# A change to a kernel

A Trainium2 kernel in Tile for eight cores. Each change is traced through the code before it is run; then its result is given, and at the end why.

## The inputs

From the reference program:

~~~python
kernel_name = 'mk_seq_postln_d1_jaxref_r8_c66989'
~~~

The reference program's inputs, by name, type and shape, before any split over the cores:

~~~text
L0_attn_x: bfloat16 [2, 1024, 128]
L0_attn_qkv_w: bfloat16 [384, 128]
L0_attn_qkv_b: bfloat16 [384]
L0_attn_out_w: bfloat16 [128, 128]
L0_attn_out_b: bfloat16 [128]
L0_ffn_ln1_weight: bfloat16 [128]
L0_ffn_ln1_bias: bfloat16 [128]
L0_ffn_ln2_weight: bfloat16 [128]
L0_ffn_ln2_bias: bfloat16 [128]
L0_ffn_qkv_weight: bfloat16 [256, 128]
L0_ffn_proj_weight: bfloat16 [128, 128]
L0_ffn_router_weight: bfloat16 [128, 8]
L0_ffn_moe_w1: bfloat16 [8, 128, 512]
L0_ffn_moe_w2: bfloat16 [8, 512, 128]
~~~

## The kernel

This version passes the check below.

~~~python
import numpy as np
import ml_dtypes
import concourse.bass as bass
import concourse.tile as tile
from concourse import mybir
from concourse.kernels.custom_comms.mesh import tile_mesh_allgather_device
F32 = mybir.dt.float32
BF16 = mybir.dt.bfloat16
ACTF = mybir.ActivationFunctionType
OP = mybir.AluOpType
AX = mybir.AxisListType
GROUPS = [list(range(8))]
EPS = 1e-5
CAP = 640.0
def input_shard_spec():
    return {}
def _tables():
    bf = ml_dtypes.bfloat16
    slopes = 0.5 ** np.arange(16, dtype=np.float64)
    idx = np.arange(128)
    eye = np.eye(128)
    upper = (idx[:, None] < idx[None, :]).astype(np.float64)
    center = eye - 1.0 / 128.0
    sq = np.concatenate([eye, upper, np.ones((128, 128)), center], axis=1).astype(bf)
    dec = np.exp(-slopes[None, :, None] * np.abs(idx[:, None, None] - idx[None, None, :]))
    dec = dec.reshape(128, 2048).astype(bf)
    fq = np.stack([np.exp(-slopes[None, :] * (128 - idx[:, None])), np.exp(-slopes[None, :] * idx[:, None])], axis=2)
    mask = (((idx[:, None] % 32) // 8) == np.arange(4)[None, :]) / np.sqrt(8.0)
    stat = np.concatenate([fq.reshape(128, 32), mask], axis=1).astype(np.float32)
    per = np.zeros((8, 128, 224 + 16), np.float32)
    for c in range(8):
        f = np.zeros((128, 7, 16, 2))
        for t in range(1, 8):
            if c + t < 8:
                f[:, t - 1, :, 0] = np.exp(-slopes[None, :] * (128 * (t - 1) + idx[:, None]))
            else:
                f[:, t - 1, :, 1] = np.exp(-slopes[None, :] * (128 * (8 - t) - idx[:, None]))
        per[c, :, :224] = f.reshape(128, 224)
        before = (np.arange(8) < c).astype(np.float32)
        per[c, :, 224:232] = before
        per[c, :, 232:240] = 1.0
    return sq, dec, stat, per
def kernel(tc, ins, outs):
    nc = tc.nc
    out = outs[0]
    ins = {k: v[:] for k, v in ins.items()}
    x = ins["L0_attn_x"]
    sq_np, dec_np, stat_np, per_np = _tables()
    sq_d = nc.inline_tensor(sq_np, name="tab_sq")
    dec_d = nc.inline_tensor(dec_np, name="tab_dec")
    stat_d = nc.inline_tensor(stat_np, name="tab_stat")
    per_d = nc.inline_tensor(per_np, name="tab_per")
    pid = nc.sync.partition_id()
    with (
        nc.allow_non_contiguous_dma("small vectors"),
        nc.allow_low_precision("bf16 matmul operands"),
        tc.sbuf_pool(name="const", bufs=1) as cp,
        tc.sbuf_pool(name="work", bufs=2) as wp,
        tc.sbuf_pool(name="probs", bufs=3) as pp,
        tc.psum_pool(name="ps_s", bufs=2) as ps_s,
        tc.psum_pool(name="ps_a", bufs=1) as ps_a,
        tc.psum_pool(name="ps_m", bufs=3) as ps_m,
    ):
        def ct(shape, dt, name):
            return cp.tile(shape, dt, name=name)
        def mt(shape, dt, name):
            return ps_m.tile(shape, dt, name=name, tag="m")
        qw_n = ct([128, 3, 128], BF16, "qw_n")
        nc.scalar.dma_start(out=qw_n[:], in_=ins["L0_attn_qkv_w"].rearrange("(a p) d -> p a d", p=128))
        sq = ct([128, 512], BF16, "sq")
        nc.scalar.dma_start(out=sq[:], in_=sq_d[:])
        ident, upper, ones, center = (sq[:, i * 128:(i + 1) * 128] for i in range(4))
        xn = []
        for t in range(8):
            xt_ = ct([128, 2, 128], BF16, f"xn{t}")
            off = ((pid + t) % 8) * 128
            nc.sync.dma_start(out=xt_[:], in_=x[:, bass.ds(off, 128), :].rearrange("b p d -> p b d"))
            xn.append(xt_)
        stat = ct([128, 36], F32, "stat")
        nc.gpsimd.dma_start(out=stat[:], in_=stat_d[:])
        rows = ct([8, 128], BF16, "rows")
        nc.gpsimd.memset(rows[:], 0.0)
        qb = ins["L0_attn_qkv_b"].rearrange("(h e d) -> e h d", e=3, d=8)
        nc.gpsimd.dma_start(out=rows[0:1, :].rearrange("p (h d) -> p h d", d=8), in_=qb[0:1])
        nc.gpsimd.dma_start(out=rows[1:2, :].rearrange("p (h d) -> p h d", d=8), in_=qb[2:3])
        for r, nm in enumerate(["L0_ffn_ln1_weight", "L0_ffn_ln1_bias", "L0_ffn_ln2_weight", "L0_ffn_ln2_bias"]):
            nc.gpsimd.dma_start(out=rows[2 + r:3 + r, :], in_=ins[nm].unsqueeze(0))
        orow = ct([1, 128], BF16, "orow")
        nc.gpsimd.dma_start(out=orow[:], in_=ins["L0_attn_out_b"].unsqueeze(0))
        per = ct([128, 240], F32, "per")
        nc.sync.dma_start(out=per[:], in_=per_d[bass.ds(pid, 1)].rearrange("o p f -> (o p) f"))
        dec = ct([128, 2, 1024], BF16, "dec")
        nc.scalar.dma_start(out=dec[:].rearrange("p a f -> p (a f)"), in_=dec_d[:])
        ow_n = ct([128, 128], BF16, "ow_n")
        nc.sync.dma_start(out=ow_n[:], in_=ins["L0_attn_out_w"])
        w2_n = ct([128, 2, 128], BF16, "w2_n")
        nc.sync.dma_start(out=w2_n[:], in_=ins["L0_ffn_qkv_weight"].rearrange("(a p) d -> p a d", p=128))
        pw_n = ct([128, 128], BF16, "pw_n")
        nc.sync.dma_start(out=pw_n[:], in_=ins["L0_ffn_proj_weight"])
        rw_b = ct([128, 8], BF16, "rw_b")
        nc.sync.dma_start(out=rw_b[:], in_=ins["L0_ffn_router_weight"])
        m1 = ct([128, 8, 512], BF16, "m1")
        nc.sync.dma_start(out=m1[:], in_=ins["L0_ffn_moe_w1"].rearrange("e d f -> d e f"))
        m2 = ct([128, 8, 4, 128], BF16, "m2")
        nc.sync.dma_start(out=m2[:], in_=ins["L0_ffn_moe_w2"].rearrange("e (c p) d -> p e c d", p=128))
        fq = stat[:, 0:32].rearrange("p (h s) -> p h s", s=2)
        mask4 = stat[:, 32:36]
        ftab = per[:, 0:224].rearrange("p (t h s) -> p t h s", t=7, h=16)
        mhalf = ct([128, 1], F32, "mhalf")
        nc.gpsimd.memset(mhalf[:], -0.5)
        ps = mt([128, 3, 128], BF16, "ps_qw")
        for a in range(3):
            nc.tensor.transpose(ps[:, a, :], qw_n[:, a, :], ident)
        wT = ct([128, 3, 16, 8], BF16, "wT")
        nc.vector.tensor_copy(wT[:], ps[:].rearrange("p a c -> p (a c)").rearrange("p (h e d) -> p e h d", e=3, d=8))
        wqT, wkT, wvT = (wT[:, i].rearrange("p h d -> p (h d)") for i in range(3))
        psr = mt([128, 8], BF16, "ps_rows")
        nc.tensor.transpose(psr[:], rows[:], ident[0:8, 0:8])
        cols = ct([128, 8], F32, "cols")
        nc.vector.tensor_copy(cols[:], psr[:])
        bq, bv, l1w, l1b, l2w, l2b = (cols[:, i:i + 1] for i in range(6))
        xT = [ct([128, 2, 128], BF16, f"xT{t}") for t in range(8)]
        kT = [ct([128, 2, 128], BF16, f"kT{t}") for t in range(8)]
        qx = [ct([128, 4, 128], BF16, f"qx{b}") for b in range(2)]
        v0 = [ct([128, 16, 9], BF16, f"v0{b}") for b in range(2)]
        vv = [[ct([128, 16, 2, 9], BF16, f"vv{b}_{t}") for t in range(1, 8)] for b in range(2)]
        for b in range(2):
            nc.gpsimd.memset(v0[b][:, :, 8:9], 1.0)
            for t in range(1, 8):
                nc.gpsimd.tensor_copy(vv[b][t - 1][:, :, :, 8:9], ftab[:, t - 1].unsqueeze(3))
        def prep(t):
            p1 = mt([128, 2, 128], BF16, "ps_xt")
            for b in range(2):
                nc.tensor.transpose(p1[:, b, :], xn[t][:, b, :], ident)
            nc.vector.tensor_copy(xT[t][:], p1[:])
            p2 = mt([128, 2, 128], F32, "ps_k")
            nc.tensor.matmul(p2[:].rearrange("p b n -> p (b n)"), wkT, xT[t][:].rearrange("p b n -> p (b n)"), start=True, stop=True)
            nc.vector.tensor_copy(kT[t][:], p2[:])
            if t == 0:
                p3 = mt([128, 2, 128], F32, "ps_q")
                nc.tensor.matmul(p3[:].rearrange("p b n -> p (b n)"), wqT, xT[0][:].rearrange("p b n -> p (b n)"), start=True, stop=True)
                for b in range(2):
                    for s in range(4):
                        nc.vector.tensor_scalar(qx[b][:, s, :], p3[:, b, :], bq, mask4[:, s:s + 1], op0=OP.add, op1=OP.mult)
            p4 = mt([128, 2, 16, 8], F32, "ps_v")
            for b in range(2):
                nc.tensor.matmul(p4[:, b].rearrange("p h d -> p (h d)"), xT[t][:, b, :], wvT, start=True, stop=True)
            for b in range(2):
                if t == 0:
                    nc.vector.tensor_copy(v0[b][:, :, 0:8], p4[:, b])
                else:
                    nc.vector.tensor_tensor(
                        vv[b][t - 1][:, :, :, 0:8],
                        p4[:, b].unsqueeze(2).broadcast_to([128, 16, 2, 8]),
                        ftab[:, t - 1].unsqueeze(3).broadcast_to([128, 16, 2, 8]),
                        op=OP.mult)
        def scores(b, t):
            for g in range(2):
                sp = ps_s.tile([128, 2, 512], F32, name="sp", tag="s")
                for rr in range(2):
                    r = 2 * g + rr
                    nc.tensor.matmul(sp[:, rr, :], kT[t][32 * r:32 * r + 32, b, :],
                                     qx[b][32 * r:32 * r + 32].rearrange("p s n -> p (s n)"), start=True, stop=True)
                pr = pp.tile([128, 8, 128], BF16, name="pr", tag="pr")
                nc.scalar.activation(pr[:].rearrange("p h n -> p (h n)"), sp[:].rearrange("p r n -> p (r n)"), ACTF.Exp)
                if t == 0:
                    pd = wp.tile([128, 8, 128], BF16, name="pd", tag="pd")
                    nc.vector.tensor_mul(pd[:].rearrange("p h n -> p (h n)"), pr[:].rearrange("p h n -> p (h n)"), dec[:, g, :])
                    pr = pd
                for hh in range(8):
                    h = 8 * g + hh
                    if t == 0:
                        nc.tensor.matmul(acc[b][:, h, 18:27], pr[:, hh, :], v0[b][:, h, :], start=(h == 0), stop=(h == 15), skip_group_check=True)
                    else:
                        nc.tensor.matmul(acc[b][:, h, 0:18], pr[:, hh, :], vv[b][t - 1][:, h].rearrange("p s d -> p (s d)"), start=False, stop=(t == 7), skip_group_check=True)
        acc = {}
        def finish_attn(b):
            t1 = wp.tile([128, 16, 2, 9], F32, name="t1", tag="t1")
            nc.vector.tensor_tensor(t1[:], acc[b][:, :, 0:18].rearrange("p h (s d) -> p h s d", s=2),
                                    fq.unsqueeze(3).broadcast_to([128, 16, 2, 9]), op=OP.mult)
            t2 = wp.tile([128, 16, 9], F32, name="t2", tag="t2")
            nc.vector.tensor_add(t2[:], t1[:, :, 0, :], acc[b][:, :, 18:27])
            nc.vector.tensor_add(t2[:], t2[:], t1[:, :, 1, :])
            rc = wp.tile([128, 16, 1], F32, name="rc", tag="rc")
            nc.vector.reciprocal(rc[:], t2[:, :, 8:9])
            o = wp.tile([128, 16, 8], BF16, name="o", tag="o")
            nc.vector.tensor_tensor(o[:], t2[:, :, 0:8], rc[:].broadcast_to([128, 16, 8]), op=OP.mult)
            return o
        def transpose_sb(src, dt, idt, name, evac=None):
            p = mt([128, 128], dt, "ps_" + name)
            nc.tensor.transpose(p[:], src, idt)
            return p
        late = {}
        def late_weights():
            p = mt([128, 4, 128], BF16, "ps_lw")
            nc.tensor.transpose(p[:, 0, :], ow_n[:], ident)
            nc.tensor.transpose(p[:, 1, :], pw_n[:], ident)
            nc.tensor.transpose(p[:, 2, :], w2_n[:, 0, :], ident)
            nc.tensor.transpose(p[:, 3, :], w2_n[:, 1, :], ident)
            lw = ct([128, 4, 128], BF16, "lw")
            nc.vector.tensor_copy(lw[:], p[:])
            late["woT"], late["wpT"] = lw[:, 0, :], lw[:, 1, :]
            w2T = lw[:, 2:4, :].rearrange("p a c -> p (a c)")
            w2s = ct([128, 256], BF16, "w2s")
            nc.vector.tensor_scalar(w2s[:], w2T, l1w, None, op0=OP.mult)
            pc = mt([128, 256], F32, "ps_c")
            nc.tensor.matmul(pc[:], center, w2s[:], start=True, stop=True)
            w2c = ct([128, 256], BF16, "w2c")
            nc.vector.tensor_copy(w2c[:], pc[:])
            late["w2c"] = w2c
            bb = ct([128, 128], BF16, "bb")
            nc.vector.tensor_copy(bb[:], l1b.broadcast_to([128, 128]))
            pb = mt([128, 256], F32, "ps_b")
            nc.tensor.matmul(pb[:], bb[:], w2T, start=True, stop=True)
            b2 = ct([128, 256], F32, "b2")
            nc.vector.tensor_copy(b2[:], pb[:])
            late["b2"] = b2
            bvb = ct([128, 1], BF16, "bvb")
            nc.vector.tensor_copy(bvb[:], bv)
            pt = mt([1, 128], F32, "ps_t")
            nc.tensor.matmul(pt[:], bvb[:], lw[:, 0, :], start=True, stop=True)
            bt = ct([1, 128], BF16, "bt")
            nc.vector.tensor_tensor(bt[:], pt[:], orow[:], op=OP.add)
            late["bt"] = bt
            rwf = ct([128, 8], F32, "rwf")
            nc.vector.tensor_copy(rwf[:], rw_b[:])
            late["rw"] = rwf
            idf = ct([128, 128], F32, "idf")
            nc.vector.tensor_copy(idf[:], ident)
            late["idf"] = idf
        def stats(src, name, two=False):
            st = wp.tile([128, 6], F32, name="st", tag="st")
            nc.vector.bn_stats(st[:], src)
            mv = wp.tile([128, 2], F32, name="mv", tag="mv" + name)
            nc.vector.bn_aggr(mv[:], st[:])
            n = 2 if two else 1
            ve = wp.tile([128, n], F32, name="ve", tag="ve" + name)
            if two:
                nc.vector.tensor_scalar(ve[:, 1:2], mv[:, 1:2], 1.0 + EPS, EPS * EPS, op0=OP.mult, op1=OP.add)
            nc.vector.tensor_scalar(ve[:, 0:1], mv[:, 1:2], EPS, None, op0=OP.add)
            rs = wp.tile([128, n], F32, name="rs", tag="rs" + name)
            nc.gpsimd.tensor_tensor(rs[:], ve[:], mhalf[:].broadcast_to([128, n]), op=OP.pow)
            return mv, rs
        st_ = {0: {}, 1: {}}
        def post_attn(b, o):
            S = st_[b]
            p = transpose_sb(o[:].rearrange("p h d -> p (h d)"), BF16, ident, "oT")
            oT = wp.tile([128, 128], BF16, name="oT", tag="oT")
            nc.vector.tensor_copy(oT[:], p[:])
            xo = xT[0][:, b, :]
            py = mt([128, 128], F32, "ps_y")
            nc.tensor.matmul(py[:], oT[:], late["woT"], start=True, stop=False)
            nc.tensor.matmul(py[:], xo, ident, start=False, stop=False)
            nc.tensor.matmul(py[:], ones[0:1, :], late["bt"][:], start=False, stop=True)
            pyT = mt([128, 128], F32, "ps_yT")
            nc.tensor.matmul(pyT[:], late["woT"], oT[:], start=True, stop=False)
            nc.tensor.matmul(pyT[:], ident, xo, start=False, stop=False)
            nc.tensor.matmul(pyT[:], late["bt"][:], ones[0:1, :], start=False, stop=True)
            yT = wp.tile([128, 128], BF16, name="yT", tag="yT")
            nc.vector.tensor_copy(yT[:], pyT[:])
            mv, rs = stats(py[:], "a", two=True)
            x1 = ct([128, 128], F32, f"x1_{b}")
            nc.vector.tensor_scalar(x1[:], py[:], mv[:, 0:1], rs[:, 0:1], op0=OP.subtract, op1=OP.mult)
            pq = mt([128, 256], F32, "ps_q2")
            nc.tensor.matmul(pq[:], yT[:], late["w2c"][:], start=True, stop=True)
            q2 = ct([128, 8, 4, 8], F32, f"q2_{b}")
            nc.vector.scalar_tensor_tensor(q2[:].rearrange("p g e d -> p (g e d)"), pq[:], rs[:, 1:2], late["b2"][:], op0=OP.mult, op1=OP.add)
            S["x1"], S["q2"] = x1, q2
            o2 = wp.tile([128, 8, 2, 8], BF16, name="o2", tag="o2")
            if b == 0:
                nc.vector.tensor_copy(o2[:], q2[:, :, 3:4, :].broadcast_to([128, 8, 2, 8]))
            else:
                a = st_[0]["q2"]
                dk = wp.tile([128, 8, 1, 8], F32, name="dk", tag="dk")
                nc.vector.tensor_sub(dk[:], q2[:, :, 2:3, :], a[:, :, 2:3, :])
                pr2 = wp.tile([128, 8, 2, 8], F32, name="pr2", tag="pr2")
                nc.vector.tensor_tensor(pr2[:], q2[:, :, 0:2, :], dk[:].broadcast_to([128, 8, 2, 8]), op=OP.mult)
                d = wp.tile([128, 8, 2], F32, name="d", tag="d")
                nc.vector.tensor_reduce(d[:], pr2[:], axis=AX.X, op=OP.add)
                th = wp.tile([128, 8, 2], F32, name="th", tag="th")
                nc.scalar.activation(th[:], d[:], ACTF.Tanh, scale=float(0.5 / np.sqrt(8.0)))
                p1 = wp.tile([128, 8, 2], F32, name="p1", tag="p1")
                nc.vector.tensor_scalar(p1[:], th[:], 0.5, 0.5, op0=OP.mult, op1=OP.add)
                dv = wp.tile([128, 8, 1, 8], F32, name="dv", tag="dv")
                nc.vector.tensor_sub(dv[:], q2[:, :, 3:4, :], a[:, :, 3:4, :])
                tm = wp.tile([128, 8, 2, 8], F32, name="tm", tag="tm")
                nc.vector.tensor_tensor(tm[:], dv[:].broadcast_to([128, 8, 2, 8]), p1[:].unsqueeze(3).broadcast_to([128, 8, 2, 8]), op=OP.mult)
                nc.vector.tensor_tensor(o2[:], tm[:], a[:, :, 3:4, :].broadcast_to([128, 8, 2, 8]), op=OP.add)
            p = transpose_sb(o2[:].rearrange("p g j d -> p (g j d)"), BF16, ident, "o2T")
            o2T = wp.tile([128, 128], BF16, name="o2T", tag="o2T")
            nc.vector.tensor_copy(o2T[:], p[:])
            ph = mt([128, 128], F32, "ps_h")
            nc.tensor.matmul(ph[:], o2T[:], late["wpT"], start=True, stop=True)
            hh = ct([128, 128], F32, f"hh_{b}")
            nc.vector.tensor_add(hh[:], ph[:], x1[:])
            base = ct([128, 128], F32, f"base_{b}")
            nc.gpsimd.tensor_tensor(base[:], hh[:], x1[:], op=OP.add)
            S["base"] = base
            mv, rs = stats(hh[:], "b")
            z = wp.tile([128, 128], F32, name="z", tag="z")
            nc.vector.tensor_scalar(z[:], hh[:], mv[:, 0:1], rs[:, 0:1], op0=OP.subtract, op1=OP.mult)
            p = transpose_sb(z[:], F32, late["idf"][:], "zT")
            x2 = ct([128, 128], BF16, f"x2_{b}")
            nc.vector.tensor_scalar(x2[:], p[:], l2w, l2b, op0=OP.mult, op1=OP.add)
            x2f = wp.tile([128, 128], F32, name="x2f", tag="x2f")
            nc.vector.tensor_scalar(x2f[:], p[:], l2w, l2b, op0=OP.mult, op1=OP.add)
            S["x2"] = x2
            pl = mt([128, 8], F32, "ps_l")
            nc.tensor.matmul(pl[:], x2f[:], late["rw"][:], start=True, stop=True)
            lg = wp.tile([128, 8], F32, name="lg", tag="lg")
            nc.vector.tensor_copy(lg[:], pl[:])
            mx = wp.tile([128, 8], F32, name="mx", tag="mx")
            nc.vector.max(mx[:], lg[:])
            ng = wp.tile([128, 1], F32, name="ng", tag="ng")
            nc.vector.tensor_scalar(ng[:], mx[:, 0:1], mx[:, 1:2], -0.5, op0=OP.add, op1=OP.mult)
            tw = wp.tile([128, 8], F32, name="tw", tag="tw")
            nc.scalar.activation(tw[:], lg[:], ACTF.Tanh, bias=ng[:])
            sel = ct([128, 8], F32, f"sel_{b}")
            nc.vector.tensor_scalar(sel[:], lg[:], mx[:, 1:2], None, op0=OP.is_ge)
            selb = ct([128, 8], BF16, f"selb_{b}")
            nc.vector.tensor_copy(selb[:], sel[:])
            w = ct([128, 8], F32, f"w_{b}")
            nc.vector.tensor_scalar(w[:], tw[:], 0.5, 0.5, op0=OP.mult, op1=OP.add)
            nc.vector.tensor_mul(w[:], w[:], sel[:])
            S["w"] = w
            pc = mt([128, 2, 8], F32, "ps_cnt")
            nc.tensor.matmul(pc[:, 0, :], upper, selb[:], start=True, stop=True)
            nc.tensor.matmul(pc[:, 1, :], ones, selb[:], start=True, stop=True)
            cnt = ct([128, 8], BF16, f"cnt_{b}")
            nc.vector.tensor_copy(cnt[:], pc[:, 1, :])
            pos = ct([128, 8], F32, f"pos_{b}")
            nc.vector.tensor_copy(pos[:], pc[:, 0, :])
            every = ct([128, 8, 8], BF16, f"every_{b}")
            tile_mesh_allgather_device(tc, every[:], cnt[:], "R p f -> S p R f", replica_groups=GROUPS)
            S["pos"], S["every"] = pos, every
        def rank_sum(every, m, name):
            tmp = wp.tile([128, 8, 8], F32, name="rtmp", tag="rtmp")
            nc.vector.tensor_tensor(tmp[:], every[:].rearrange("p r e -> p e r"), m.unsqueeze(1).broadcast_to([128, 8, 8]), op=OP.mult)
            r = wp.tile([128, 8], F32, name=name, tag=name)
            nc.vector.tensor_reduce(r[:], tmp[:], axis=AX.X, op=OP.add)
            return r
        def weights(b):
            S = st_[b]
            pos = S["pos"]
            before, allr = per[:, 224:232], per[:, 232:240]
            r0 = rank_sum(S["every"], before, "r0")
            pf = wp.tile([128, 8], F32, name="pf", tag="pf")
            nc.vector.tensor_add(pf[:], pos[:], r0[:])
            if b == 1:
                r1 = rank_sum(st_[0]["every"], allr, "r1")
                nc.vector.tensor_add(pf[:], pf[:], r1[:])
            wk = ct([128, 8], F32, f"wk_{b}")
            kp = wp.tile([128, 8], F32, name="kp", tag="kp")
            nc.vector.tensor_scalar(kp[:], pf[:], CAP, None, op0=OP.is_lt)
            nc.vector.tensor_mul(wk[:], kp[:], S["w"][:])
            S["wk"] = wk
        fin = ct([128, 2, 128], BF16, "fin")
        def moe(b):
            S = st_[b]
            am = ct([128, 128], F32, f"am_{b}")
            acts = []
            for e2 in range(4):
                g = ps_s.tile([128, 2, 4, 128], F32, name="g", tag="s")
                for j in range(2):
                    for c in range(4):
                        nc.tensor.matmul(g[:, j, c, :], m1[:, 2 * e2 + j, 128 * c:128 * c + 128], S["x2"][:], start=True, stop=True)
                ac = pp.tile([128, 2, 4, 128], BF16, name="ac", tag="ac")
                nc.scalar.activation(ac[:].rearrange("p j c n -> p (j c n)"), g[:].rearrange("p j c n -> p (j c n)"), ACTF.Gelu)
                acts.append(ac)
                p = mt([128, 2, 128], F32, "ps_e")
                for j in range(2):
                    for c in range(4):
                        nc.tensor.matmul(p[:, j, :], ac[:, j, c, :], m2[:, 2 * e2 + j, c, :], start=(c == 0), stop=(c == 3))
                for j in range(2):
                    e = 2 * e2 + j
                    prev = S["base"] if e == 0 else am
                    nc.vector.scalar_tensor_tensor(am[:], p[:, j, :], S["wk"][:, e:e + 1], prev[:], op0=OP.mult, op1=OP.add)
            mv, rs = stats(am[:], "c")
            nc.vector.tensor_scalar(fin[:, b, :], am[:], mv[:, 0:1], rs[:, 0:1], op0=OP.subtract, op1=OP.mult)
        prep(0)
        acc[0] = ps_a.tile([128, 16, 27], F32, name="acc0", tag="acc")
        for t in range(8):
            if t < 7:
                prep(t + 1)
            scores(0, t)
        late_weights()
        o = finish_attn(0)
        acc[1] = ps_a.tile([128, 16, 27], F32, name="acc1", tag="acc")
        post_attn(0, o)
        for t in range(8):
            scores(1, t)
        o = finish_attn(1)
        post_attn(1, o)
        weights(0)
        moe(0)
        weights(1)
        moe(1)
        gat = ct([128, 8, 2, 128], BF16, "gat")
        tile_mesh_allgather_device(tc, gat[:].rearrange("p r s d -> p r (s d)"), fin[:].rearrange("p s d -> p (s d)"), "R p f -> S p R f", replica_groups=GROUPS)
        for b, eng in ((0, nc.sync), (1, nc.scalar)):
            eng.dma_start(out=out[b].rearrange("(r p) d -> p r d", p=128), in_=gat[:, :, b, :])
~~~

## The check

Each version is built for the chip and then run in the instruction-level simulator with its race detector on. The run must end, and the outputs must be finite and agree with the reference within bounds. A version can fail by a data race, a semaphore race, a deadlock, NaN or inf, wrong values, a read of memory that it has not written, or a refusal by the build. The simulator fills memory that was never written with NaN and refuses most reads of bytes that still belong to an earlier tile. Tile gives a tile its slot at its first write; tiles of one tag take their slots in the order in which the code first writes them, while other ready work may be reordered; a deadlock over slots is found when the kernel is built.

## Change 1, to the kernel above

~~~diff
--- before.py
+++ after.py
@@ -14,6 +14,10 @@
 CAP = 640.0
 def input_shard_spec():
     return {}
+def _slots(c):
+    pair = (c & 4) | ((c & 2) ^ 2)
+    quad = (c & 4) ^ 4
+    return [c, c ^ 1, pair, pair + 1, quad, quad + 1, quad + 2, quad + 3]
 def _tables():
     bf = ml_dtypes.bfloat16
     slopes = 0.5 ** np.arange(16, dtype=np.float64)
@@ -21,31 +25,31 @@
     eye = np.eye(128)
     upper = (idx[:, None] < idx[None, :]).astype(np.float64)
     center = eye - 1.0 / 128.0
-    sq = np.concatenate([eye, upper, np.ones((128, 128)), center], axis=1).astype(bf)
+    head = ((idx[:, None] // 8) == np.arange(16)[None, :]).astype(np.float64)
+    first = np.concatenate([eye, head], axis=1).astype(bf)
+    sq = np.concatenate([upper, np.ones((128, 128)), center], axis=1).astype(bf)
     dec = np.exp(-slopes[None, :, None] * np.abs(idx[:, None, None] - idx[None, None, :]))
     dec = dec.reshape(128, 2048).astype(bf)
     fq = np.stack([np.exp(-slopes[None, :] * (128 - idx[:, None])), np.exp(-slopes[None, :] * idx[:, None])], axis=2)
-    mask = (((idx[:, None] % 32) // 8) == np.arange(4)[None, :]) / np.sqrt(8.0)
-    stat = np.concatenate([fq.reshape(128, 32), mask], axis=1).astype(np.float32)
-    per = np.zeros((8, 128, 224 + 16), np.float32)
+    stat = fq.reshape(128, 32).astype(np.float32)
+    per = np.zeros((8, 128, 224 + 8), np.float32)
     for c in range(8):
         f = np.zeros((128, 7, 16, 2))
-        for t in range(1, 8):
-            if c + t < 8:
-                f[:, t - 1, :, 0] = np.exp(-slopes[None, :] * (128 * (t - 1) + idx[:, None]))
+        for t, j in enumerate(_slots(c)[1:]):
+            if j > c:
+                f[:, t, :, 0] = np.exp(-slopes[None, :] * (128 * (j - c - 1) + idx[:, None]))
             else:
-                f[:, t - 1, :, 1] = np.exp(-slopes[None, :] * (128 * (8 - t) - idx[:, None]))
+                f[:, t, :, 1] = np.exp(-slopes[None, :] * (128 * (c - j) - idx[:, None]))
         per[c, :, :224] = f.reshape(128, 224)
-        before = (np.arange(8) < c).astype(np.float32)
-        per[c, :, 224:232] = before
-        per[c, :, 232:240] = 1.0
-    return sq, dec, stat, per
+        per[c, :, 224:232] = (np.arange(8) < c).astype(np.float32)
+    return first, sq, dec, stat, per
 def kernel(tc, ins, outs):
     nc = tc.nc
     out = outs[0]
     ins = {k: v[:] for k, v in ins.items()}
     x = ins["L0_attn_x"]
-    sq_np, dec_np, stat_np, per_np = _tables()
+    first_np, sq_np, dec_np, stat_np, per_np = _tables()
+    first_d = nc.inline_tensor(first_np, name="tab_first")
     sq_d = nc.inline_tensor(sq_np, name="tab_sq")
     dec_d = nc.inline_tensor(dec_np, name="tab_dec")
     stat_d = nc.inline_tensor(stat_np, name="tab_stat")
@@ -56,41 +60,51 @@
         nc.allow_low_precision("bf16 matmul operands"),
         tc.sbuf_pool(name="const", bufs=1) as cp,
         tc.sbuf_pool(name="work", bufs=2) as wp,
-        tc.sbuf_pool(name="probs", bufs=3) as pp,
+        tc.sbuf_pool(name="probs", bufs=4) as pp,
         tc.psum_pool(name="ps_s", bufs=2) as ps_s,
-        tc.psum_pool(name="ps_a", bufs=1) as ps_a,
-        tc.psum_pool(name="ps_m", bufs=3) as ps_m,
+        tc.psum_pool(name="ps_a", bufs=2) as ps_a,
+        tc.psum_pool(name="ps_m", bufs=2) as ps_m,
     ):
         def ct(shape, dt, name):
             return cp.tile(shape, dt, name=name)
         def mt(shape, dt, name):
             return ps_m.tile(shape, dt, name=name, tag="m")
+        first = ct([128, 144], BF16, "first")
+        nc.scalar.dma_start(out=first[:], in_=first_d[:])
+        ident, head = first[:, 0:128], first[:, 128:144]
         qw_n = ct([128, 3, 128], BF16, "qw_n")
         nc.scalar.dma_start(out=qw_n[:], in_=ins["L0_attn_qkv_w"].rearrange("(a p) d -> p a d", p=128))
-        sq = ct([128, 512], BF16, "sq")
-        nc.scalar.dma_start(out=sq[:], in_=sq_d[:])
-        ident, upper, ones, center = (sq[:, i * 128:(i + 1) * 128] for i in range(4))
-        xn = []
-        for t in range(8):
-            xt_ = ct([128, 2, 128], BF16, f"xn{t}")
-            off = ((pid + t) % 8) * 128
-            nc.sync.dma_start(out=xt_[:], in_=x[:, bass.ds(off, 128), :].rearrange("b p d -> p b d"))
-            xn.append(xt_)
-        stat = ct([128, 36], F32, "stat")
+        qbr = ct([1, 16, 3, 8], BF16, "qbr")
+        nc.scalar.dma_start(out=qbr[:].rearrange("p h e d -> p (h e d)"), in_=ins["L0_attn_qkv_b"].unsqueeze(0))
+        qbp = ct([1, 3, 16, 8], BF16, "qbp")
+        nc.gpsimd.tensor_copy(qbp[:], qbr[:].rearrange("p h e d -> p e h d"))
+        c2 = (pid & 4) + 2 - (pid & 2)
+        c4 = 4 - (pid & 4)
+        c1 = (pid & 6) + 1 - (pid & 1)
+        xn0 = ct([128, 2, 128], BF16, "xn0")
+        nc.sync.dma_start(out=xn0[:], in_=x[:, bass.ds(pid * 128, 128), :].rearrange("b p d -> p b d"))
+        xn1 = ct([128, 2, 128], BF16, "xn1")
+        nc.sync.dma_start(out=xn1[:], in_=x[:, bass.ds(c1 * 128, 128), :].rearrange("b p d -> p b d"))
+        per = ct([128, 232], F32, "per")
+        nc.sync.dma_start(out=per[:], in_=per_d[bass.ds(pid, 1)].rearrange("o p f -> (o p) f"))
+        xn2 = [ct([128, 2, 128], BF16, f"xn2{b}") for b in range(2)]
+        xn4 = [ct([128, 4, 128], BF16, f"xn4{b}") for b in range(2)]
+        dec = ct([128, 2, 1024], BF16, "dec")
+        for b in range(2):
+            nc.sync.dma_start(out=xn2[b][:], in_=x[b, bass.ds(c2 * 128, 256), :].rearrange("(n p) d -> p n d", p=128))
+            nc.sync.dma_start(out=xn4[b][:], in_=x[b, bass.ds(c4 * 128, 512), :].rearrange("(n p) d -> p n d", p=128))
+            if b == 0:
+                nc.sync.dma_start(out=dec[:].rearrange("p a f -> p (a f)"), in_=dec_d[:])
+        stat = ct([128, 32], F32, "stat")
         nc.gpsimd.dma_start(out=stat[:], in_=stat_d[:])
-        rows = ct([8, 128], BF16, "rows")
-        nc.gpsimd.memset(rows[:], 0.0)
-        qb = ins["L0_attn_qkv_b"].rearrange("(h e d) -> e h d", e=3, d=8)
-        nc.gpsimd.dma_start(out=rows[0:1, :].rearrange("p (h d) -> p h d", d=8), in_=qb[0:1])
-        nc.gpsimd.dma_start(out=rows[1:2, :].rearrange("p (h d) -> p h d", d=8), in_=qb[2:3])
+        sq = ct([128, 384], BF16, "sq")
+        nc.gpsimd.dma_start(out=sq[:], in_=sq_d[:])
+        upper, ones, center = (sq[:, i * 128:(i + 1) * 128] for i in range(3))
+        rows = ct([4, 128], BF16, "rows")
         for r, nm in enumerate(["L0_ffn_ln1_weight", "L0_ffn_ln1_bias", "L0_ffn_ln2_weight", "L0_ffn_ln2_bias"]):
-            nc.gpsimd.dma_start(out=rows[2 + r:3 + r, :], in_=ins[nm].unsqueeze(0))
+            nc.gpsimd.dma_start(out=rows[r:r + 1, :], in_=ins[nm].unsqueeze(0))
         orow = ct([1, 128], BF16, "orow")
         nc.gpsimd.dma_start(out=orow[:], in_=ins["L0_attn_out_b"].unsqueeze(0))
-        per = ct([128, 240], F32, "per")
-        nc.sync.dma_start(out=per[:], in_=per_d[bass.ds(pid, 1)].rearrange("o p f -> (o p) f"))
-        dec = ct([128, 2, 1024], BF16, "dec")
-        nc.scalar.dma_start(out=dec[:].rearrange("p a f -> p (a f)"), in_=dec_d[:])
         ow_n = ct([128, 128], BF16, "ow_n")
         nc.sync.dma_start(out=ow_n[:], in_=ins["L0_attn_out_w"])
         w2_n = ct([128, 2, 128], BF16, "w2_n")
@@ -103,95 +117,123 @@
         nc.sync.dma_start(out=m1[:], in_=ins["L0_ffn_moe_w1"].rearrange("e d f -> d e f"))
         m2 = ct([128, 8, 4, 128], BF16, "m2")
         nc.sync.dma_start(out=m2[:], in_=ins["L0_ffn_moe_w2"].rearrange("e (c p) d -> p e c d", p=128))
-        fq = stat[:, 0:32].rearrange("p (h s) -> p h s", s=2)
-        mask4 = stat[:, 32:36]
+        fq = stat[:].rearrange("p (h s) -> p h s", s=2)
         ftab = per[:, 0:224].rearrange("p (t h s) -> p t h s", t=7, h=16)
+        before = per[:, 224:232]
         mhalf = ct([128, 1], F32, "mhalf")
         nc.gpsimd.memset(mhalf[:], -0.5)
+        one_row = ct([1, 128], BF16, "one_row")
+        nc.gpsimd.memset(one_row[:], 1.0)
         ps = mt([128, 3, 128], BF16, "ps_qw")
         for a in range(3):
             nc.tensor.transpose(ps[:, a, :], qw_n[:, a, :], ident)
         wT = ct([128, 3, 16, 8], BF16, "wT")
         nc.vector.tensor_copy(wT[:], ps[:].rearrange("p a c -> p (a c)").rearrange("p (h e d) -> p e h d", e=3, d=8))
         wqT, wkT, wvT = (wT[:, i].rearrange("p h d -> p (h d)") for i in range(3))
-        psr = mt([128, 8], BF16, "ps_rows")
-        nc.tensor.transpose(psr[:], rows[:], ident[0:8, 0:8])
-        cols = ct([128, 8], F32, "cols")
-        nc.vector.tensor_copy(cols[:], psr[:])
-        bq, bv, l1w, l1b, l2w, l2b = (cols[:, i:i + 1] for i in range(6))
-        xT = [ct([128, 2, 128], BF16, f"xT{t}") for t in range(8)]
-        kT = [ct([128, 2, 128], BF16, f"kT{t}") for t in range(8)]
-        qx = [ct([128, 4, 128], BF16, f"qx{b}") for b in range(2)]
+        hm = ct([128, 16, 128], BF16, "hm")
+        nc.vector.tensor_copy(hm[:, 0:8], head[:, 0:8].unsqueeze(2).broadcast_to([128, 8, 128]))
+        nc.gpsimd.tensor_copy(hm[:, 8:16], head[:, 8:16].unsqueeze(2).broadcast_to([128, 8, 128]))
+        xTo = [ct([128, 128], BF16, f"xTo{b}") for b in range(2)]
+        xTg = [{1: ct([128, 1, 128], BF16, f"xTa{b}"), 2: ct([128, 2, 128], BF16, f"xTb{b}"), 4: ct([128, 4, 128], BF16, f"xTc{b}")} for b in range(2)]
+        kTg = [{0: ct([128, 1, 128], BF16, f"kTo{b}"), 1: ct([128, 1, 128], BF16, f"kTa{b}"), 2: ct([128, 2, 128], BF16, f"kTb{b}"), 4: ct([128, 4, 128], BF16, f"kTc{b}")} for b in range(2)]
+        qx = [[ct([128, 8, 128], BF16, f"qx{b}{g}") for g in range(2)] for b in range(2)]
         v0 = [ct([128, 16, 9], BF16, f"v0{b}") for b in range(2)]
         vv = [[ct([128, 16, 2, 9], BF16, f"vv{b}_{t}") for t in range(1, 8)] for b in range(2)]
         for b in range(2):
             nc.gpsimd.memset(v0[b][:, :, 8:9], 1.0)
             for t in range(1, 8):
                 nc.gpsimd.tensor_copy(vv[b][t - 1][:, :, :, 8:9], ftab[:, t - 1].unsqueeze(3))
-        def prep(t):
-            p1 = mt([128, 2, 128], BF16, "ps_xt")
-            for b in range(2):
-                nc.tensor.transpose(p1[:, b, :], xn[t][:, b, :], ident)
-            nc.vector.tensor_copy(xT[t][:], p1[:])
-            p2 = mt([128, 2, 128], F32, "ps_k")
-            nc.tensor.matmul(p2[:].rearrange("p b n -> p (b n)"), wkT, xT[t][:].rearrange("p b n -> p (b n)"), start=True, stop=True)
-            nc.vector.tensor_copy(kT[t][:], p2[:])
-            if t == 0:
-                p3 = mt([128, 2, 128], F32, "ps_q")
-                nc.tensor.matmul(p3[:].rearrange("p b n -> p (b n)"), wqT, xT[0][:].rearrange("p b n -> p (b n)"), start=True, stop=True)
-                for b in range(2):
-                    for s in range(4):
-                        nc.vector.tensor_scalar(qx[b][:, s, :], p3[:, b, :], bq, mask4[:, s:s + 1], op0=OP.add, op1=OP.mult)
-            p4 = mt([128, 2, 16, 8], F32, "ps_v")
-            for b in range(2):
-                nc.tensor.matmul(p4[:, b].rearrange("p h d -> p (h d)"), xT[t][:, b, :], wvT, start=True, stop=True)
-            for b in range(2):
-                if t == 0:
-                    nc.vector.tensor_copy(v0[b][:, :, 0:8], p4[:, b])
+        def group(k):
+            return (0, 1) if k == 0 else (k, k)
+        def prep(b, k):
+            n = max(k, 1)
+            src = {0: xn0[:, b:b + 1, :], 1: xn1[:, b:b + 1, :], 2: xn2[b][:], 4: xn4[b][:]}[k]
+            p1 = mt([128, n, 128], BF16, "ps_xt")
+            for i in range(n):
+                nc.tensor.transpose(p1[:, i, :], src[:, i, :], ident)
+            dst = xTo[b][:].unsqueeze(1) if k == 0 else xTg[b][k][:]
+            nc.vector.tensor_copy(dst, p1[:])
+            p2 = mt([128, n, 128], F32, "ps_k")
+            nc.tensor.matmul(p2[:].rearrange("p n j -> p (n j)"), wkT, dst.rearrange("p n j -> p (n j)"), start=True, stop=True)
+            if k == 0:
+                p3 = mt([128, 128], F32, "ps_q")
+                nc.tensor.matmul(p3[:], wqT, xTo[b][:], start=True, stop=False)
+                nc.tensor.matmul(p3[:], qbp[:, 0].rearrange("p h d -> p (h d)"), one_row[:], start=False, stop=True)
+            nc.vector.tensor_copy(kTg[b][k][:], p2[:])
+            if k == 0:
+                qs = ct([128, 128], BF16, f"qs{b}")
+                if b == 0:
+                    nc.scalar.activation(qs[:], p3[:], ACTF.Identity, scale=float(1 / np.sqrt(8.0)))
                 else:
+                    nc.vector.tensor_scalar(qs[:], p3[:], float(1 / np.sqrt(8.0)), None, op0=OP.mult)
+                for g in range(2):
+                    nc.vector.tensor_tensor(qx[b][g][:], qs[:].unsqueeze(1).broadcast_to([128, 8, 128]), hm[:, 8 * g:8 * g + 8], op=OP.mult)
+        def prep_v(b, k):
+            n = max(k, 1)
+            dst = xTo[b][:].unsqueeze(1) if k == 0 else xTg[b][k][:]
+            p4 = mt([128, n, 16, 8], F32, "ps_v")
+            for i in range(n):
+                nc.tensor.matmul(p4[:, i].rearrange("p h d -> p (h d)"), dst[:, i, :], wvT, start=True, stop=True)
+            for i in range(n):
+                if k == 0:
+                    nc.vector.tensor_copy(v0[b][:, :, 0:8], p4[:, 0])
+                else:
+                    t = k + i
                     nc.vector.tensor_tensor(
                         vv[b][t - 1][:, :, :, 0:8],
-                        p4[:, b].unsqueeze(2).broadcast_to([128, 16, 2, 8]),
+                        p4[:, i].unsqueeze(2).broadcast_to([128, 16, 2, 8]),
                         ftab[:, t - 1].unsqueeze(3).broadcast_to([128, 16, 2, 8]),
                         op=OP.mult)
-        def scores(b, t):
-            for g in range(2):
-                sp = ps_s.tile([128, 2, 512], F32, name="sp", tag="s")
-                for rr in range(2):
-                    r = 2 * g + rr
-                    nc.tensor.matmul(sp[:, rr, :], kT[t][32 * r:32 * r + 32, b, :],
-                                     qx[b][32 * r:32 * r + 32].rearrange("p s n -> p (s n)"), start=True, stop=True)
-                pr = pp.tile([128, 8, 128], BF16, name="pr", tag="pr")
-                nc.scalar.activation(pr[:].rearrange("p h n -> p (h n)"), sp[:].rearrange("p r n -> p (r n)"), ACTF.Exp)
+        def kblock(b, t):
+            k = 0 if t == 0 else 1 if t == 1 else 2 if t < 4 else 4
+            return kTg[b][k][:, t - k if k else 0, :]
+        acc = {}
+        def chunk(b, t, g):
+            sp = ps_s.tile([128, 2, 512], F32, name="sp", tag="s")
+            for j in range(2):
+                nc.tensor.matmul(sp[:, j, :], kblock(b, t), qx[b][g][:, 4 * j:4 * j + 4, :].rearrange("p s n -> p (s n)"), start=True, stop=True)
+            pr = pp.tile([128, 8, 128], BF16, name="pr", tag="pr")
+            nc.scalar.activation(pr[:].rearrange("p h n -> p (h n)"), sp[:].rearrange("p r n -> p (r n)"), ACTF.Exp)
+            if t == 0:
+                pd = wp.tile([128, 8, 128], BF16, name="pd", tag="pd")
+                nc.vector.tensor_mul(pd[:].rearrange("p h n -> p (h n)"), pr[:].rearrange("p h n -> p (h n)"), dec[:, g, :])
+                pr = pd
+            if (b, g) not in acc:
+                acc[b, g] = ps_a.tile([128, 8, 27], F32, name=f"acc{b}{g}", tag="a")
+            for hh in range(8):
+                h = 8 * g + hh
                 if t == 0:
-                    pd = wp.tile([128, 8, 128], BF16, name="pd", tag="pd")
-                    nc.vector.tensor_mul(pd[:].rearrange("p h n -> p (h n)"), pr[:].rearrange("p h n -> p (h n)"), dec[:, g, :])
-                    pr = pd
-                for hh in range(8):
-                    h = 8 * g + hh
-                    if t == 0:
-                        nc.tensor.matmul(acc[b][:, h, 18:27], pr[:, hh, :], v0[b][:, h, :], start=(h == 0), stop=(h == 15), skip_group_check=True)
-                    else:
-                        nc.tensor.matmul(acc[b][:, h, 0:18], pr[:, hh, :], vv[b][t - 1][:, h].rearrange("p s d -> p (s d)"), start=False, stop=(t == 7), skip_group_check=True)
-        acc = {}
-        def finish_attn(b):
-            t1 = wp.tile([128, 16, 2, 9], F32, name="t1", tag="t1")
-            nc.vector.tensor_tensor(t1[:], acc[b][:, :, 0:18].rearrange("p h (s d) -> p h s d", s=2),
-                                    fq.unsqueeze(3).broadcast_to([128, 16, 2, 9]), op=OP.mult)
-            t2 = wp.tile([128, 16, 9], F32, name="t2", tag="t2")
-            nc.vector.tensor_add(t2[:], t1[:, :, 0, :], acc[b][:, :, 18:27])
+                    nc.tensor.matmul(acc[b, g][:, hh, 18:27], pr[:, hh, :], v0[b][:, h, :], start=(hh == 0), stop=(hh == 7), skip_group_check=True)
+                else:
+                    nc.tensor.matmul(acc[b, g][:, hh, 0:18], pr[:, hh, :], vv[b][t - 1][:, h].rearrange("p s d -> p (s d)"), start=False, stop=(t == 7), skip_group_check=True)
+        oo = {}
+        def finish_attn(b, g):
+            a = acc[b, g]
+            if g == 0:
+                oo[b] = ct([128, 16, 8], BF16, f"o{b}")
+            t1 = wp.tile([128, 8, 2, 9], F32, name="t1", tag="t1")
+            nc.vector.tensor_tensor(t1[:], a[:, :, 0:18].rearrange("p h (s d) -> p h s d", s=2),
+                                    fq[:, 8 * g:8 * g + 8].unsqueeze(3).broadcast_to([128, 8, 2, 9]), op=OP.mult)
+            t2 = wp.tile([128, 8, 9], F32, name="t2", tag="t2")
+            nc.vector.tensor_add(t2[:], t1[:, :, 0, :], a[:, :, 18:27])
             nc.vector.tensor_add(t2[:], t2[:], t1[:, :, 1, :])
-            rc = wp.tile([128, 16, 1], F32, name="rc", tag="rc")
+            rc = wp.tile([128, 8, 1], F32, name="rc", tag="rc")
             nc.vector.reciprocal(rc[:], t2[:, :, 8:9])
-            o = wp.tile([128, 16, 8], BF16, name="o", tag="o")
-            nc.vector.tensor_tensor(o[:], t2[:, :, 0:8], rc[:].broadcast_to([128, 16, 8]), op=OP.mult)
-            return o
+            nc.vector.tensor_tensor(oo[b][:, 8 * g:8 * g + 8, :], t2[:, :, 0:8], rc[:].broadcast_to([128, 8, 8]), op=OP.mult)
         def transpose_sb(src, dt, idt, name, evac=None):
             p = mt([128, 128], dt, "ps_" + name)
             nc.tensor.transpose(p[:], src, idt)
             return p
         late = {}
         def late_weights():
+            psr = mt([128, 4], BF16, "ps_rows")
+            nc.tensor.transpose(psr[:], rows[:], ident[0:4, 0:4])
+            cols = ct([128, 4], F32, "cols")
+            nc.vector.tensor_copy(cols[:], psr[:])
+            l1w, l1b, l2w, l2b = (cols[:, i:i + 1] for i in range(4))
+            late["l2w"], late["l2b"] = l2w, l2b
+            bvp = mt([128, 1], F32, "ps_bv")
+            nc.tensor.matmul(bvp[:], qbp[:, 2].rearrange("p h d -> p (h d)"), one_row[:, 0:1], start=True, stop=True)
             p = mt([128, 4, 128], BF16, "ps_lw")
             nc.tensor.transpose(p[:, 0, :], ow_n[:], ident)
             nc.tensor.transpose(p[:, 1, :], pw_n[:], ident)
@@ -216,7 +258,7 @@
             nc.vector.tensor_copy(b2[:], pb[:])
             late["b2"] = b2
             bvb = ct([128, 1], BF16, "bvb")
-            nc.vector.tensor_copy(bvb[:], bv)
+            nc.vector.tensor_copy(bvb[:], bvp[:])
             pt = mt([1, 128], F32, "ps_t")
             nc.tensor.matmul(pt[:], bvb[:], lw[:, 0, :], start=True, stop=True)
             bt = ct([1, 128], BF16, "bt")
@@ -242,25 +284,27 @@
             nc.gpsimd.tensor_tensor(rs[:], ve[:], mhalf[:].broadcast_to([128, n]), op=OP.pow)
             return mv, rs
         st_ = {0: {}, 1: {}}
-        def post_attn(b, o):
+        def pre_y(b):
+            py = mt([128, 2, 128], F32, "ps_y")
+            xo = xTo[b][:]
+            nc.tensor.matmul(py[:, 0, :], xo, ident, start=True, stop=False, skip_group_check=True)
+            nc.tensor.matmul(py[:, 0, :], ones[0:1, :], late["bt"][:], start=False, stop=False, skip_group_check=True)
+            nc.tensor.matmul(py[:, 1, :], ident, xo, start=False, stop=False, skip_group_check=True)
+            nc.tensor.matmul(py[:, 1, :], late["bt"][:], ones[0:1, :], start=False, stop=False, skip_group_check=True)
+            return py
+        def post_attn(b, pyy):
             S = st_[b]
-            p = transpose_sb(o[:].rearrange("p h d -> p (h d)"), BF16, ident, "oT")
+            p = transpose_sb(oo[b][:].rearrange("p h d -> p (h d)"), BF16, ident, "oT")
             oT = wp.tile([128, 128], BF16, name="oT", tag="oT")
             nc.vector.tensor_copy(oT[:], p[:])
-            xo = xT[0][:, b, :]
-            py = mt([128, 128], F32, "ps_y")
-            nc.tensor.matmul(py[:], oT[:], late["woT"], start=True, stop=False)
-            nc.tensor.matmul(py[:], xo, ident, start=False, stop=False)
-            nc.tensor.matmul(py[:], ones[0:1, :], late["bt"][:], start=False, stop=True)
-            pyT = mt([128, 128], F32, "ps_yT")
-            nc.tensor.matmul(pyT[:], late["woT"], oT[:], start=True, stop=False)
-            nc.tensor.matmul(pyT[:], ident, xo, start=False, stop=False)
-            nc.tensor.matmul(pyT[:], late["bt"][:], ones[0:1, :], start=False, stop=True)
+            nc.tensor.matmul(pyy[:, 1, :], late["woT"], oT[:], start=False, stop=True, skip_group_check=True)
+            nc.tensor.matmul(pyy[:, 0, :], oT[:], late["woT"], start=False, stop=True, skip_group_check=True)
+            py, pyT = pyy[:, 0, :], pyy[:, 1, :]
             yT = wp.tile([128, 128], BF16, name="yT", tag="yT")
-            nc.vector.tensor_copy(yT[:], pyT[:])
-            mv, rs = stats(py[:], "a", two=True)
+            nc.vector.tensor_copy(yT[:], pyT)
+            mv, rs = stats(py, "a", two=True)
             x1 = ct([128, 128], F32, f"x1_{b}")
-            nc.vector.tensor_scalar(x1[:], py[:], mv[:, 0:1], rs[:, 0:1], op0=OP.subtract, op1=OP.mult)
+            nc.vector.tensor_scalar(x1[:], py, mv[:, 0:1], rs[:, 0:1], op0=OP.subtract, op1=OP.mult)
             pq = mt([128, 256], F32, "ps_q2")
             nc.tensor.matmul(pq[:], yT[:], late["w2c"][:], start=True, stop=True)
             q2 = ct([128, 8, 4, 8], F32, f"q2_{b}")
@@ -279,13 +323,14 @@
                 nc.vector.tensor_reduce(d[:], pr2[:], axis=AX.X, op=OP.add)
                 th = wp.tile([128, 8, 2], F32, name="th", tag="th")
                 nc.scalar.activation(th[:], d[:], ACTF.Tanh, scale=float(0.5 / np.sqrt(8.0)))
-                p1 = wp.tile([128, 8, 2], F32, name="p1", tag="p1")
-                nc.vector.tensor_scalar(p1[:], th[:], 0.5, 0.5, op0=OP.mult, op1=OP.add)
-                dv = wp.tile([128, 8, 1, 8], F32, name="dv", tag="dv")
-                nc.vector.tensor_sub(dv[:], q2[:, :, 3:4, :], a[:, :, 3:4, :])
+                dvh = wp.tile([128, 8, 1, 8], F32, name="dvh", tag="dvh")
+                nc.vector.tensor_sub(dvh[:], q2[:, :, 3:4, :], a[:, :, 3:4, :])
+                nc.vector.tensor_scalar(dvh[:], dvh[:], 0.5, None, op0=OP.mult)
+                vm = wp.tile([128, 8, 1, 8], F32, name="vm", tag="vm")
+                nc.vector.tensor_add(vm[:], dvh[:], a[:, :, 3:4, :])
                 tm = wp.tile([128, 8, 2, 8], F32, name="tm", tag="tm")
-                nc.vector.tensor_tensor(tm[:], dv[:].broadcast_to([128, 8, 2, 8]), p1[:].unsqueeze(3).broadcast_to([128, 8, 2, 8]), op=OP.mult)
-                nc.vector.tensor_tensor(o2[:], tm[:], a[:, :, 3:4, :].broadcast_to([128, 8, 2, 8]), op=OP.add)
+                nc.vector.tensor_tensor(tm[:], dvh[:].broadcast_to([128, 8, 2, 8]), th[:].unsqueeze(3).broadcast_to([128, 8, 2, 8]), op=OP.mult)
+                nc.vector.tensor_tensor(o2[:], tm[:], vm[:].broadcast_to([128, 8, 2, 8]), op=OP.add)
             p = transpose_sb(o2[:].rearrange("p g j d -> p (g j d)"), BF16, ident, "o2T")
             o2T = wp.tile([128, 128], BF16, name="o2T", tag="o2T")
             nc.vector.tensor_copy(o2T[:], p[:])
@@ -301,9 +346,9 @@
             nc.vector.tensor_scalar(z[:], hh[:], mv[:, 0:1], rs[:, 0:1], op0=OP.subtract, op1=OP.mult)
             p = transpose_sb(z[:], F32, late["idf"][:], "zT")
             x2 = ct([128, 128], BF16, f"x2_{b}")
-            nc.vector.tensor_scalar(x2[:], p[:], l2w, l2b, op0=OP.mult, op1=OP.add)
+            nc.vector.tensor_scalar(x2[:], p[:], late["l2w"], late["l2b"], op0=OP.mult, op1=OP.add)
             x2f = wp.tile([128, 128], F32, name="x2f", tag="x2f")
-            nc.vector.tensor_scalar(x2f[:], p[:], l2w, l2b, op0=OP.mult, op1=OP.add)
+            nc.vector.tensor_scalar(x2f[:], p[:], late["l2w"], late["l2b"], op0=OP.mult, op1=OP.add)
             S["x2"] = x2
             pl = mt([128, 8], F32, "ps_l")
             nc.tensor.matmul(pl[:], x2f[:], late["rw"][:], start=True, stop=True)
@@ -334,6 +379,10 @@
             tile_mesh_allgather_device(tc, every[:], cnt[:], "R p f -> S p R f", replica_groups=GROUPS)
             S["pos"], S["every"] = pos, every
         def rank_sum(every, m, name):
+            if m is None:
+                r = wp.tile([128, 8], F32, name=name, tag=name)
+                nc.vector.tensor_reduce(r[:], every[:].rearrange("p r e -> p e r"), axis=AX.X, op=OP.add)
+                return r
             tmp = wp.tile([128, 8, 8], F32, name="rtmp", tag="rtmp")
             nc.vector.tensor_tensor(tmp[:], every[:].rearrange("p r e -> p e r"), m.unsqueeze(1).broadcast_to([128, 8, 8]), op=OP.mult)
             r = wp.tile([128, 8], F32, name=name, tag=name)
@@ -342,12 +391,11 @@
         def weights(b):
             S = st_[b]
             pos = S["pos"]
-            before, allr = per[:, 224:232], per[:, 232:240]
             r0 = rank_sum(S["every"], before, "r0")
             pf = wp.tile([128, 8], F32, name="pf", tag="pf")
             nc.vector.tensor_add(pf[:], pos[:], r0[:])
             if b == 1:
-                r1 = rank_sum(st_[0]["every"], allr, "r1")
+                r1 = rank_sum(st_[0]["every"], None, "r1")
                 nc.vector.tensor_add(pf[:], pf[:], r1[:])
             wk = ct([128, 8], F32, f"wk_{b}")
             kp = wp.tile([128, 8], F32, name="kp", tag="kp")
@@ -367,7 +415,7 @@
                 ac = pp.tile([128, 2, 4, 128], BF16, name="ac", tag="ac")
                 nc.scalar.activation(ac[:].rearrange("p j c n -> p (j c n)"), g[:].rearrange("p j c n -> p (j c n)"), ACTF.Gelu)
                 acts.append(ac)
-                p = mt([128, 2, 128], F32, "ps_e")
+                p = ps_a.tile([128, 2, 128], F32, name="ps_e", tag="a")
                 for j in range(2):
                     for c in range(4):
                         nc.tensor.matmul(p[:, j, :], ac[:, j, c, :], m2[:, 2 * e2 + j, c, :], start=(c == 0), stop=(c == 3))
@@ -377,20 +425,57 @@
                     nc.vector.scalar_tensor_tensor(am[:], p[:, j, :], S["wk"][:, e:e + 1], prev[:], op0=OP.mult, op1=OP.add)
             mv, rs = stats(am[:], "c")
             nc.vector.tensor_scalar(fin[:, b, :], am[:], mv[:, 0:1], rs[:, 0:1], op0=OP.subtract, op1=OP.mult)
-        prep(0)
-        acc[0] = ps_a.tile([128, 16, 27], F32, name="acc0", tag="acc")
+        prep(0, 0)
+        chunk(0, 0, 0)
+        chunk(0, 0, 1)
+        prep(0, 1)
+        prep_v(0, 0)
+        prep_v(0, 1)
+        chunk(0, 1, 0)
+        chunk(0, 1, 1)
+        prep(0, 2)
+        prep_v(0, 2)
+        chunk(0, 2, 0)
+        chunk(0, 2, 1)
+        prep(0, 4)
+        chunk(0, 3, 0)
+        chunk(0, 3, 1)
+        prep_v(0, 4)
+        chunk(0, 4, 0)
+        chunk(0, 4, 1)
+        late_weights()
+        chunk(0, 5, 0)
+        chunk(0, 5, 1)
+        prep(1, 0)
+        prep_v(1, 0)
+        chunk(0, 6, 0)
+        chunk(0, 6, 1)
+        prep(1, 1)
+        prep_v(1, 1)
+        chunk(0, 7, 0)
+        chunk(0, 7, 1)
+        chunk(1, 0, 0)
+        finish_attn(0, 0)
+        finish_attn(0, 1)
+        chunk(1, 1, 0)
+        prep(1, 2)
+        prep_v(1, 2)
+        chunk(1, 2, 0)
+        chunk(1, 3, 0)
+        prep(1, 4)
+        prep_v(1, 4)
+        chunk(1, 4, 0)
+        chunk(1, 5, 0)
+        chunk(1, 6, 0)
+        chunk(1, 7, 0)
+        py = pre_y(0)
+        post_attn(0, py)
         for t in range(8):
-            if t < 7:
-                prep(t + 1)
-            scores(0, t)
-        late_weights()
-        o = finish_attn(0)
-        acc[1] = ps_a.tile([128, 16, 27], F32, name="acc1", tag="acc")
-        post_attn(0, o)
-        for t in range(8):
-            scores(1, t)
-        o = finish_attn(1)
-        post_attn(1, o)
+            chunk(1, t, 1)
+        finish_attn(1, 0)
+        py = pre_y(1)
+        finish_attn(1, 1)
+        post_attn(1, py)
         weights(0)
         moe(0)
         weights(1)
~~~

### Trace

1. The diff in order, no judgement.
 - `_slots(c)` and `_tables`: new core order; `first` [128,144] (identity, head mask), `sq` cut to 384 columns, `stat` to 32, `per` to 232.
 - Pools: `probs` 3→4 bufs, `ps_a` 1→2, `ps_m` 3→2.
 - Loads: `first`, `qbr`/`qbp`, `xn0`, `xn1`, `xn2`, `xn4` at offsets from `pid`; `rows` becomes [4,128].
 - `one_row`, `hm`; `xTo`, `xTg`, `kTg` replace the per-`t` tiles, `qx[b][g]` the per-`b` `qx`.
 - `prep` is split into `prep(b, k)` (transposes, K, Q) and `prep_v(b, k)` (V).
 - `scores` becomes `chunk(b, t, g)`; `acc[b, g]` is [128,8,27], tag "a"; `finish_attn(b, g)` writes `oo[b]`.
 - `late_weights` takes over the column vectors and `bvp`; `pre_y` opens `py` [128,2,128] early.
 - The second-token blend uses `dvh`, `vm`; `rank_sum` accepts `None`; `ps_e` moves to tag "a".
 - The main sequence is rewritten by hand.

2. Tables and core indices. For c=5: `pair` = 4|(0^2) = 6, `quad` = 0, so the list is [5,4,6,7,0,1,2,3]. The kernel computes `c1` = 4+1-1 = 4, `c2` = 4+2-0 = 6, `c4` = 4-4 = 0. They agree. For c=0: [0,1,2,3,4..7], with c1=1, c2=2, c4=4. For `j > c`, `128 * (j - c - 1) + idx` plus `128 - idx` from `fq` makes the distance 128(j-c)+k-q. The other branch gives 128(c-j)-k+q. Both are right. How the builder lowers `pid & 4` is not printed, so nothing rests on it.

3. PSUM space. `ps_s`: 2 × 4 KiB = 4 banks. `ps_a`: [128,8,27] F32 is 864 bytes and `ps_e` is 1024 bytes, one bank each, 2 banks. `ps_m`: the largest is `p4` with n=4, 4×16×8×4 = 2048 bytes, exactly one bank, 2 banks. Total 8, which is what the Trainium skill's page on PSUM gives per partition. SBUF growth is small against 208 KiB: `hm` 4 KiB, `qx` 8 KiB against 2 KiB before, two extra `probs` slots of 2 KiB.

4. The load hunk. `qbr` [1,16,3,8] receives 384 elements; `qbp` permutes to e-h-d. `one_row` is set to 1.0 before its first use in `prep(0, 0)`. In `p3`, K=1 operands `qbp[:, 0]` and `one_row` are both on partition 0, and the group runs start=True then start=False over the same region, giving Q plus bias. `hm[p, h, n]` is 1 where p//8 = h, so the full K=128 contraction with `kblock` selects one head. This closes.

5. `kblock`: t=0 →k=0, index 0; t=1 →k=1, index 0; t=3 →k=2, index 1; t=7 →k=4, index 3. `prep(0,4)` precedes `chunk(0, 4, 0)`, `prep(0,2)` precedes `chunk(0, 2, 0)`, `prep(1,4)` precedes `chunk(1, 4, 0)`. Every K block is written first.

6. V blocks, the other operand of `chunk`. Does each `chunk` find its V written? For t=0 the line is `nc.tensor.matmul(acc[b, g][:, hh, 18:27], pr[:, hh, :], v0[b][:, h, :], ...)`, which reads columns 0 to 8 of head h. The writers of `v0[0]` are `nc.gpsimd.memset(v0[b][:, :, 8:9], 1.0)`, covering column 8 only, and `nc.vector.tensor_copy(v0[b][:, :, 0:8], p4[:, 0])`, which now sits in `prep_v`, not `prep`.
 The sequence begins `prep(0, 0)`, `chunk(0, 0, 0)`, `chunk(0, 0, 1)`, `prep(0, 1)`, `prep_v(0, 0)`. At `chunk(0, 0, 0)`, columns 0 to 7 of all 16 heads of `v0[0]` have had no write.

7. Could something delay that matmul until V exists? `chunk` is an ordinary function that emits the matmul when called, with no deferred list. Dependencies are recorded in the order the code issues instructions: at the matmul the only earlier writer overlapping `v0[0][:, h, :]` is the memset. The later copy is a write after a read, so it is ordered behind the eight matmuls of each of the two chunks. Reordering of ready work therefore cannot move the copy ahead of them. In the old code `prep(0)` contained the V copy and ran before `scores(0, 0)`, so the split removed the ordering.

8. What do the bytes hold? `v0` tiles are in `const`, one buffer each under their own names, so no earlier tile owned them. They were never written, and the simulator holds NaN there. The matmul for h=0 reads 8 such columns on all 128 partitions. The products land in `acc[0,0][:, 0, 18:26]`, and `finish_attn(0, 0)` would carry them through `t2` to `oo[0]`.

9. The other V reads. `chunk(0, 1, *)` follows `prep_v(0, 1)`; `chunk(0, 2, *)` and `chunk(0, 3, *)` follow `prep_v(0, 2)`; `chunk(0, 4, *)` follows `prep_v(0, 4)`. For b=1, `prep_v(1, 0)` precedes `chunk(1, 0, 0)` and `prep_v(1, 1)` precedes `chunk(1, 1, 0)`. Only the t=0 pair of b=0 is out of order.

10. Slots of tag "a". First writes: acc00, acc01, acc10, acc11, then `ps_e`. `chunk(1, 0, 0)` is written before `finish_attn(0, 0)`, so acc10 must wait for acc00. Does that close a cycle? `finish_attn(0, 0)` needs only acc00 and `fq`, on VectorE, and nothing in it needs acc10. The `pd` multiply ahead of it depends on the scores, not on acc10. The finish can be scheduled first; no cycle.

11. Slots of tag "m", two. In `late_weights`, `bvp` stays live until `bvb`, whose copy needs only `bvp`; the rest pass through the other slot, or `bvb` is issued early. In `post_attn`, `py` holds one slot and `oT`'s transpose the other; `pq` needs `yT`, and the transpose tile is by then read. No cycle appears.

12. Written bits. In `py`, the first matmul on `py[:, 0, :]` has start=True, which by the Trainium skill's page on PSUM clears the bits of the whole bank; `py[:, 1, :]` then overwrites on its first start=False write and adds after. In `acc[b, g]`, hh=0 at t=0 clears the bank, and columns 0:18 overwrite at t=1. Both are sound.

13. The blend: v = a + dv·(0.5·th + 0.5) = `vm` + `dvh`·th with `dvh` = dv/2 and `vm` = a + dv/2. It matches the old form.

14. Weighing. The fault of steps 6 to 8 is certain on every schedule and is met at the first accumulation matmul. It is a read of never-written SBUF, with NaN as its visible content. Whether the run reports the read itself or the NaN it produces is not settled by the code; the read comes first. The forecast is a failure by a read of unwritten memory, with NaN as the nearest alternative label.

Verdict before the run: it reads memory that it has not written, or goes out of bounds (chance of passing: 3 in 100).

### Result

The version read memory that it had not written, or went out of bounds.

~~~text
concourse.bass_interp.WorkerFailure: Worker process crashed during simulation: 1 (exit code 1), 2 (exit code 1), 3 (exit code 1), 4 (exit code 1), 5 (exit code 1), 6 (exit code 1), 7 (exit code 1), 8 (exit code 1)
Worker 1 raised RuntimeError: Attempt to read data for sbuf tensor v00_194 (id: 52) accessed memory that's partially uninitialized
(The other workers' errors are in this exception's `raised`, and on stderr.)
~~~

## Trying a fix

Step 6 found this fault: `v00_194` is the tile `v0[0]` (`f"v0{b}"` with b = 0). "Partially uninitialized" fits it, since column 8 of each head is set and columns 0 to 7 are not. Calling `prep_v(0, 0)` before `chunk(0, 0, 0)` supplies them.

~~~diff
--- before.py
+++ after.py
@@ -427,8 +427,8 @@
             nc.vector.tensor_scalar(fin[:, b, :], am[:], mv[:, 0:1], rs[:, 0:1], op0=OP.subtract, op1=OP.mult)
         prep(0, 0)
+        prep_v(0, 0)
         chunk(0, 0, 0)
         chunk(0, 0, 1)
         prep(0, 1)
-        prep_v(0, 0)
         prep_v(0, 1)
         chunk(0, 1, 0)
~~~

All 128 data columns of `v0[0]` are now written before either t = 0 chunk reads them, and every other V call already precedes its chunks. The move adds no tile: `ps_v` takes a tag "m" slot after `ps_k` and `ps_q`, whose readers wait for nothing later. What remains is a fault hidden behind the crash, in accumulation order within a bank; none shows in the code. Chance of passing: 86 in 100.

The patched version passed the check.

The run confirms that V has to be written before the accumulation matmuls of `chunk(0, 0, 0)`, and the check found no second fault; the patched version was not run on a chip. The patch cures the fault and keeps the rest of the change. It gives up the placing of both t = 0 chunks ahead of that V block. Moving only their accumulation matmuls behind `prep_v(0, 0)` would also supply the columns.

## Why change 1 failed

The rule is that Tile records dependencies in the order in which the code issues instructions: a write issued after a read of the same bytes is held behind it and never supplies it. `chunk` issues its scores and its accumulation matmuls in one call, so V has to be issued before the call. Before the change, `prep(0)` made the V copy before `scores(0, 0)`.

A chip would be harmed as well (not run): the order in the code makes the matmul accumulate whatever SBUF held, and no later line replaces it.

The trace in hindsight. The forecast was right. Steps 6 to 8 decided it and hold. Recounted: `ps_v` with n=4 is 2048 bytes, `acc` 864, `ps_e` 1024, eight banks in all; the offsets `c1`, `c2` and `c4` for core 5 match `_slots(5)`. Step 14 left open whether the read or its NaN would be reported; the result settles that the read is refused. Steps 10 and 11 argue that no slot cycle exists; the failing version reached simulation, so its build found none, and the patched version passed the whole check.

To carry over. When a preparation function is split in two and the call sequence is rewritten by hand, check for each operand of the consumer that its writing half is called before the consumer is emitted, since Tile orders a later write after the read; a schedule that assumes deferred consumers needs the deferral in the code.
